# A change to a kernel

A Trainium2 kernel in raw Bass. Each change is traced through the code before it is run; then its result is given, and at the end why.

## The inputs

From the reference program:

~~~python
kernel_name = 'mk_flamingo_gated_d2_seqx_r4_9dbcd0'
~~~

The reference program's inputs, by name, type and shape:

~~~text
x: float32 [8, 512, 256]
ctx_1024: float32 [8, 512, 256]
g_xattn: float32 [2]
g_ffn: float32 [2]
L0_xattn_gamma_media: float32 [256]
L0_xattn_beta_media: float32 [256]
L0_xattn_gamma_lat: float32 [256]
L0_xattn_beta_lat: float32 [256]
L0_xattn_Wq: float32 [256, 1024]
L0_xattn_bq: float32 [1024]
L0_xattn_Wkv: float32 [256, 2048]
L0_xattn_bkv: float32 [2048]
L0_xattn_Wo: float32 [1024, 256]
L0_xattn_bo: float32 [256]
L0_ffn_Wg: float32 [256, 16]
L0_ffn_w1: float32 [16, 256, 1024]
L0_ffn_w2: float32 [16, 1024, 256]
L1_xattn_w_q: float32 [256, 256]
L1_xattn_w_k: float32 [256, 256]
L1_xattn_w_v: float32 [256, 256]
L1_xattn_w_o: float32 [256, 256]
L1_ffn_gate_w: float32 [8, 256]
L1_ffn_gate_bias: float32 [8]
L1_ffn_w1: float32 [8, 512, 256]
L1_ffn_w2: float32 [8, 256, 512]
L1_ffn_w3: float32 [8, 512, 256]
L1_ffn_sw1: float32 [512, 256]
L1_ffn_sw2: float32 [256, 512]
L1_ffn_sw3: float32 [512, 256]
~~~

## The kernel

This version passes the check below. Parts that the changes do not touch are left out, as marked.

~~~python
from contextlib import ExitStack
import numpy as np
import concourse.bass as bass
from concourse import mybir
ALU = mybir.AluOpType
ACT = mybir.ActivationFunctionType
AX = mybir.AxisListType
F32 = mybir.dt.float32
F32R = mybir.dt.float32r
I32 = mybir.dt.int32
P = 128
B, S, D = 8, 512, 256
TB = S // P
NT = B * TB
DC = D // P
BANK = 512
EPS = 1e-5
H0, DH0 = 8, 128
INNER = H0 * DH0
KV0 = 2 * S
KT0 = KV0 // P
def mm3(pe, out, l_hi, l_lo, r_hi, r_lo, start, stop):
    pe.matmul(out, l_hi, r_hi, start=start, stop=False)
    pe.matmul(out, l_hi, r_lo, start=False, stop=False)
    return pe.matmul(out, l_lo, r_hi, start=False, stop=stop)
def known(v, value):
    return isinstance(v, int) and v == value
def flat(ap):
    n = len(ap.shape) - 1
    names = "abcd"[:n]
    return ap.rearrange(f"p {' '.join(names)} -> p ({' '.join(names)})") if n > 1 else ap
def pick(ap, i):
    one = ap[:, i:i + 1] if isinstance(i, int) else ap[:, bass.ds(i, 1)]
    return one.rearrange("p o n -> p (o n)")
def layer0_attention(nc, t_in, K, tg, route, x1_dram, tables, qk_dram):
    ident = K.ident
    with ExitStack() as ctx:
        def sb(name, shape, dt=F32):
            return ctx.enter_context(nc.sbuf_tensor("a_" + name, shape, dt))
        def sem(name):
            return ctx.enter_context(nc.semaphore("a_" + name))
        w_stage = sb("w_stage", [P, 2, 2, DC, DH0])
        wqk = [sb("wqk_hi", [P, 2, 2, DC, DH0], F32R), sb("wqk_lo", [P, 2, 2, DC, DH0], F32R)]
        wv = [sb("wv_hi", [P, DC, INNER], F32R), sb("wv_lo", [P, DC, INNER], F32R)]
        wo = [sb("wo_hi", [P, H0, D], F32R), sb("wo_lo", [P, H0, D], F32R)]
        affine = sb("affine", [P, 4, D])
        bias = sb("bias", [P, H0, 3])
        qk_bias = sb("qk_bias", [P, 2, 2])
        tbo = sb("tbo", [P, D])
        x_in = sb("x_in", [P, 2 * TB, D])
        y = sb("y", [P, 2 * TB, D])
        stats = sb("stats", [P, 2 * TB, 6])
        mv = sb("mv", [P, 2 * TB, 2])
        var = sb("var", [P, 2 * TB])
        rstd = sb("rstd", [P, 2 * TB])
        vtmp = sb("vtmp", [P, TB])
        consts = sb("consts", [P, 4])
        x_acc = route.x_acc
        kvT = [sb("kvT_hi", [P, DC, KV0], F32R), sb("kvT_lo", [P, DC, KV0], F32R)]
        zero = sb("zero", [P, 1024])
        blank = sb("blank", [P, RT, WIDE])
        zT = zero[:].rearrange("p (c n) -> p c n", c=DC)
        qT = [sb("qT_hi", [P, 2, S], F32R), sb("qT_lo", [P, 2, S], F32R)]
        kT = [sb("kT_hi", [P, 2, KV0], F32R), sb("kT_lo", [P, 2, KV0], F32R)]
        v = [sb("v_hi", [P, KT0, 2 * DH0], F32R), sb("v_lo", [P, KT0, 2 * DH0], F32R)]
        neg_max = sb("neg_max", [P, TB])
        row_sum = sb("row_sum", [P, 2, TB])
        inv_sum = sb("inv_sum", [P, 2, TB])
        prob = sb("prob", [P, TB, KV0])
        pT = [sb("pT_hi", [P, KT0, S], F32R), sb("pT_lo", [P, KT0, S], F32R)]
        oT = [sb("oT_hi", [P, S], F32R), sb("oT_lo", [P, S], F32R)]
        pj = ctx.enter_context(nc.psum_tensor("a_pj", [P, 2, BANK], F32))
        ps_s = ctx.enter_context(nc.psum_tensor("a_scores", [P, 2, KV0], F32))
        ps_t = ctx.enter_context(nc.psum_tensor("a_probT", [P, 2, BANK], F32))
        loaded = sem("loaded")
        lat_affine, media_affine, bias_load, tg_load, wv_load, wo_load = (
            sem(name) for name in ("lat_affine", "media_affine", "bias_load", "tg_load", "wv_load", "wo_load"))
        ctx_load = sem("ctx_load")
        cleared, blank_set = sem("cleared"), sem("blank_set")
        w_load = [sem("w_load_A"), sem("w_load_B")]
        w_split = sem("w_split")
        big_hi = sem("big_hi")
# ... lines 83 to 88 stand in the diff
        rstd_ready = sem("rstd_ready")
        y_ready = sem("y_ready")
        pj_full = sem("pj_full")
        pj_out = sem("pj_out")
        hi_done = sem("hi_done")
        s_full = sem("s_full")
        max_done = sem("max_done")
        exp_done = sem("exp_done")
        inv_done = sem("inv_done")
        t_full = sem("t_full")
        t_hi = sem("t_hi")
        t_out = sem("t_out")
        bias_row = sem("bias_row")
        scaled = sem("scaled")
        bn_done = sem("bn_done")
        aggr_done = sem("aggr_done")
        acc_init = sem("acc_init")
        stored = sem("stored")
        (x_d, ctx_d, g_x, g_f, gm, bm, gl, bl, wq_d, bq_d, wkv_d, bkv_d, wo_d, bo_d) = t_in
        xv = x_d.rearrange("b (t p) d -> p b t d", p=P)
        cv = ctx_d.rearrange("b (t p) d -> p b t d", p=P)
        x1v = x1_dram.rearrange("b (t p) d -> p b t d", p=P)
        wq_v = wq_d.rearrange("(c p) (h d) -> p h c d", p=P, d=DH0)
        wk_v = wkv_d[:, 0:INNER].rearrange("(c p) (h d) -> p h c d", p=P, d=DH0)
        wv_v = wkv_d[:, INNER:].rearrange("(c p) n -> p c n", p=P)
        wo_v = wo_d.rearrange("(h p) n -> p h n", p=DH0)
        N_CONST = 2
        wv_in, wo_in = x_acc[:].rearrange("p a t d -> p (a t d)"), prob[:, 2:4, :]
        N_CLEARED = 16 * len(tables) + 256
        def at(v4, i):
            return v4[:, bass.ds(i, 1)].rearrange("p o t d -> p (o t) d")
        FIRST = (("pro", 2), ("pro", 3), ("qk", 0), ("pro", 0), ("pro", 1), ("qk", 1), ("qk", 2))
        def plan(b, hp, par):
            n = 8 * b + 2 * hp + par
            if par == 0:
                steps = "scores0 turn3 qk0 qk1 scores1 fin0 scores2 fin1 turn0 scores3 qk2 v0 turn1 v1 v2 out0 turn2 v3 out1"
            elif hp == 1 and b:
                steps = "scores0 turn3 qk0 zt0 scores1 fin0 scores2 fin1 zt1 turn0 scores3 lg0 qk1 turn1 qk2 out0 turn2 out1"
            elif hp == 2 and b:
                steps = "scores0 turn3 qk0 scores1 fin0 scores2 fin1 cn0 turn0 scores3 qk1 turn1 qk2 out0 turn2 out1"
            elif hp < 3:
                steps = "scores0 turn3 qk0 scores1 fin0 scores2 fin1 turn0 scores3 qk1 turn1 qk2 out0 turn2 out1"
            elif b < B - 1:
                steps = "scores0 turn3 pro2 scores1 pro3 scores2 fin0 scores3 fin1 qk0 turn0 pro0 qk2 turn1 pro1 out0 qk1 turn2 out1"
            else:
                steps = "scores0 turn3 scores1 fin0 scores2 fin1 turn0 scores3 turn1 out0 turn2 out1"
            steps = [(step[:-1], int(step[-1])) for step in steps.split()]
            if n == 0:
                steps = [step for step in steps if step[0] not in ("fin", "out") and step != ("turn", 3)]
            return steps
        def is_use(step):
            return step[0] in ("qk", "v", "out", "pro", "zt", "lg", "cn") or step == ("fin", 1)
        def highs(step):
            return step[0] in ("qk", "v", "pro") or step == ("fin", 1)
        START, HIGH_START, FIN_DONE, OUT_DONE, KEYS_DONE = [7], [7], {}, {}, {0: 7}
        ROUTED = {}
        for n in range(B * H0):
            uses = [step for step in plan(n // 8, n % 8 // 2, n % 2) if is_use(step)]
            if ("qk", 2) in uses:
                KEYS_DONE[n + 1] = START[n] + max(uses.index(("qk", 1)), uses.index(("qk", 2))) + 1
            for use in (("zt", 1), ("lg", 0), ("cn", 0)):
                if use in uses:
                    ROUTED[use, n // 8 - 1] = START[n] + uses.index(use) + 1
            if n:
                FIN_DONE[n - 1] = START[n] + uses.index(("fin", 1)) + 1
                OUT_DONE[n - 1] = START[n] + uses.index(("out", 1)) + 1
            START.append(START[n] + len(uses))
            HIGH_START.append(HIGH_START[n] + sum(highs(use) for use in uses))
        FIN_DONE[B * H0 - 1], OUT_DONE[B * H0 - 1] = START[-1] + 1, START[-1] + 3
        def qk_dst(part, j, par):
            if j == 0:
                return qT[part][:, par]
            return kT[part][:, par, (j - 1) * S:j * S]
        block = ctx.enter_context(nc.Block())
        def batches(eng, pair):
            for b in range(B):
                for hp in range(4):
                    pair(b, hp)
        @block.sync
        def _(sp):
# ... lines 169 to 190 left out
            sp.wait_ge(set_up, 1)
            wide = tables[0].rearrange("(p k r) d -> p k (r d)", p=P, r=1024 // D)
            dma(wide, zero[:].rearrange("p (o n) -> p o n", o=1).to_broadcast([P, wide.shape[1], 1024])).then_inc(cleared, 16)
# ... lines 194 to 197 left out
            for par in range(2):
                for c in range(DC):
                    for empty in (32, 96):
                        q_none = qk_dram[par, 0, c, empty:empty + 16].rearrange("r (j k) n -> r j (k n)", k=2)
                        dma(q_none, zero[0:16].rearrange("p (o n) -> p o n", o=1).to_broadcast([16, 2, 1024])).then_inc(cleared, 16)
                        k_ones = qk_dram[par, 1, c, empty:empty + 16].rearrange("r j (k n) -> r (j k) n", n=P)
                        dma(k_ones, K.ones[0:16].rearrange("p (o n) -> p o n", o=1).to_broadcast([16, 16, P])).then_inc(cleared, 16)
            def batch(b):
                if not known(b, 0):
                    sp.wait_ge(pj_out, OUT_DONE[8 * b - 1])
                    dma(at(x1v, b - 1), x_acc[:, (b - 1) % 2]).then_inc(stored, 16)
# ... lines 209 to 287 left out
        def _(act):
# ... lines 289 to 324 left out
            def exp(n, qt, par):
# ... lines 326 to 328 left out
                a(prob[:, qt, :], ps_s[:, qt % 2, :], ACT.Exp, bias=neg_max[:, qt:qt + 1],
# ... lines 330 to 360 left out
        def _(dve):
# ... lines 362 to 366 left out
            def use_bank(use, u, k, bank, n, par, b):
# ... lines 368 to 377 left out
                    lo(flat(v[1][:, 2 * j:2 * j + 2, :]), src, flat(v[0][:, 2 * j:2 * j + 2, :])).then_inc(pj_out, 1)
                elif kind == "pro":
                    c, half = j % 2, j // 2
                    span = slice(half * S, (half + 1) * S)
                    lo(kvT[1][:, c, span], src, kvT[0][:, c, span]).then_inc(pj_out, 1)
                elif kind == "out":
                    if j == 0:
                        dve.wait_ge(pj_out, u)
                        dve.wait_ge(acc_init, (n - 1) // 8 + 1)
                        dve.wait_ge(inv_done, n)
                    for t in range(2):
                        tile = x_acc[:, (n - 1) // 8 % 2, 2 * j + t]
                        last = ve.scalar_tensor_tensor(tile, src[:, t * D:(t + 1) * D], inv_sum[:, 1 - par, 2 * j + t:2 * j + t + 1], tile, ALU.mult, ALU.add)
                    last.then_inc(pj_out, 1)
                elif kind == "zt":
                    if n // 8 == 1 and j == 0:
                        dve.wait_ge(cleared, N_CLEARED)
                    ve.tensor_copy(zT[:, j], src).then_inc(pj_out, 1)
                elif kind == "lg":
                    ve.tensor_copy(flat(route.logits[:]), src[:, 0:TB * E0]).then_inc(pj_out, 1)
                elif kind == "cn":
                    ve.tensor_copy(flat(route.counts[:]), src[:, 0:2 * TB * E0]).then_inc(pj_out, 1)
                else:
                    lo(oT[1][:], src, oT[0][:]).then_inc(pj_out, 1)
            def set_qk_bias(h, par):
                ve.tensor_copy(qk_bias[:, par, :], pick(bias[:], h)[:, 0:2]).then_inc(qk_bias_set, 1)
            def prob_low(n, qt):
                for half in range(2):
                    dve.wait_ge(t_hi, 8 * n + 2 * qt + half + 1)
                    dst = pT[1][:, 4 * half:4 * half + 4, qt * P:(qt + 1) * P]
                    src = pT[0][:, 4 * half:4 * half + 4, qt * P:(qt + 1) * P]
                    lo(dst, ps_t[:, half, :].rearrange("p (k q) -> p k q", k=4), src).then_inc(t_out, 1)
            def row_max(n, qt):
                dve.wait_ge(s_full, 4 * n + qt + 1)
                ve.tensor_reduce(neg_max[:, qt:qt + 1], ps_s[:, qt % 2, :], AX.X, ALU.max, negate=True).then_inc(max_done, 1)
            def invert_sums(n, par):
                dve.wait_ge(exp_done, 4 * n + 4)
                ve.reciprocal(inv_sum[:, par, :], row_sum[:, par, :]).then_inc(inv_done, 1)
            def first_statistics(half):
                done, tiles = 4 * (1 - half), slice(half * TB, half * TB + TB)
                for t in range(half * TB, half * TB + TB):
                    ve.bn_stats(stats[:, t, :], x_in[:, t, :]).then_inc(bn_done, 1)
                for i in range(TB):
                    dve.wait_ge(bn_done, done + i + 1)
                    ve.bn_aggr(mv[:, half * TB + i, :], stats[:, half * TB + i, :]).then_inc(aggr_done, 1)
                dve.wait_ge(aggr_done, done + TB)
                spread = flat(mv[:, tiles, 1:2])
                ve.tensor_scalar(var[:, tiles], spread, EPS, None, ALU.add).then_inc(stats_ready, 1)
            def statistics(b, part):
                T = 2 * TB
                if part == 0:
                    dve.wait_ge(x_load, 16 * b + 16)
                    dve.wait_ge(ctx_load, 16 * b + 16)
                for t in ((0, 1, 2), (3, 4, 5), (6, 7))[part]:
                    if t:
                        dve.wait_ge(bn_done, T * b + t)
                    ve.bn_stats(stats[:, t, :], x_in[:, t, :]).then_inc(bn_done, 1)
                    if t:
                        ve.bn_aggr(mv[:, t - 1, :], stats[:, t - 1, :]).then_inc(aggr_done, 1)
                if part < 2:
                    return
                dve.wait_ge(bn_done, T * b + T)
                dve.wait_ge(aggr_done, T * b + T - 1)
                ve.tensor_scalar(var[:, 0:T - 1], flat(mv[:, 0:T - 1, 1:2]), EPS, None, ALU.add).then_inc(stats_ready, 1)
                ve.bn_aggr(mv[:, T - 1, :], stats[:, T - 1, :]).then_inc(aggr_done, 1)
                dve.wait_ge(aggr_done, T * b + T)
                ve.tensor_scalar(var[:, T - 1:], flat(mv[:, T - 1:, 1:2]), EPS, None, ALU.add).then_inc(stats_ready, 1)
            def normalise(b, tiles):
                for t in tiles:
                    gamma = affine[:, 2 * (t // TB)]
                    ve.scalar_tensor_tensor(y[:, t, :], x_in[:, t, :], mv[:, t, 0:1], gamma, ALU.subtract, ALU.mult).then_inc(scaled, 1)
                dve.wait_ge(rstd_ready, b + 2 if b else 2 - tiles[0] // TB)
                for t in tiles:
                    dve.wait_ge(scaled, 8 * b + (t + TB) % 8 + 1)
                    beta = affine[:, 2 * (t // TB) + 1]
                    ve.scalar_tensor_tensor(y[:, t, :], y[:, t, :], rstd[:, t:t + 1], beta, ALU.mult, ALU.add).then_inc(y_ready, 1)
            def init_acc(b):
                if b == 0:
                    dve.wait_ge(big_lo, 1)
                if b >= 2:
# ... lines 458 to 463 stand in the diff
            dve.wait_ge(ctx_load, 16)
            first_statistics(0)
            dve.wait_ge(lat_affine, 32)
            normalise(0, (4, 5, 6, 7))
            dve.wait_ge(bias_load, 48)
            ve.tensor_scalar(bias[:, :, 0:1], bias[:, :, 0:1], DH0 ** -0.5, None, ALU.mult).then_inc(set_up, 1)
            dve.wait_ge(set_up, 2)
            set_qk_bias(0, 0)
            dve.wait_ge(media_affine, 32)
            normalise(0, (0, 1))
            for u in range(2):
                use_bank(FIRST[u], u, u, u % 2, -1, 1, 0)
            normalise(0, (2, 3))
            for u in range(2, 7):
                use_bank(FIRST[u], u, u, u % 2, -1, 1, 0)
            dve.wait_ge(bias_row, 1)
            dve.wait_ge(loaded, 16 * N_CONST)
            ve.tensor_tensor(tbo[:], tbo[:], ps_t[:, 0, 0:D], ALU.add).then_inc(set_up, 1)
            dve.wait_ge(big_hi, 3)
            dve.wait_ge(set_up, 3)
            ve.tensor_scalar(tbo[:], tbo[:], tg[:, 0:1], None, ALU.mult).then_inc(set_up, 1)
            dve.wait_ge(set_up, 4)
            def step(b, hp, par):
                n = 8 * b + 2 * hp + par
                u, k = START[n], HIGH_START[n]
                if n < 8 * B - 1:
                    set_qk_bias((n + 1) % H0, 1 - par)
                if n:
                    invert_sums(n - 1, 1 - par)
                ahead = b < B - 1
                late = None
                for kind, j in plan(b, hp, par):
                    if kind == "pro" and j > 1:
                        late = (kind, j)
                        continue
                    if kind == "scores":
                        row_max(n, j)
                        if late:
                            use_bank(late, u, k, u % 2, n, par, b + 1)
                            u, k = u + 1, k + highs(late)
                            late = None
                    elif kind == "turn":
                        prob_low(n - (j == 3), j)
                    elif is_use((kind, j)):
                        use_bank((kind, j), u, k, u % 2, n, par, b + 1)
                        u, k = u + 1, k + highs((kind, j))
                    at, after = (hp, par), (kind, j)
                    if n == 0 and after == ("scores", 0):
                        ve.tensor_tensor(flat(wv[1][:]), wv_in, flat(wv[0][:]).bitcast(F32), ALU.subtract).then_inc(big_lo, 1)
                    elif n == 0 and after == ("scores", 1):
                        ve.scalar_tensor_tensor(flat(wo[1][:]), flat(wo_in), tg[:, 0:1], flat(wo[0][:]).bitcast(F32), ALU.mult, ALU.subtract).then_inc(big_lo, 1)
                    if after == ("scores", 1):
                        if at == (0, 0):
                            init_acc(b)
                        elif at == (0, 1) and b:
                            route_measure(route, dve, b - 1)
                        elif at == (1, 0) and ahead:
                            statistics(b + 1, 0)
                        elif at == (1, 1) and ahead:
                            statistics(b + 1, 2)
                        elif at == (2, 0) and b:
                            dve.wait_ge(pj_out, ROUTED[("lg", 0), b - 1])
                            route_relate(route, dve, b - 1)
                        elif at == (2, 1) and ahead:
                            normalise(b + 1, (4, 5))
                        elif at == (3, 0):
                            if ahead:
                                normalise(b + 1, (0, 1))
                            if b:
                                dve.wait_ge(pj_out, ROUTED[("cn", 0), b - 1])
                                route_add_up(route, dve, b - 1)
                    elif after == ("scores", 2):
                        if at == (0, 1) and b:
                            route_normalise(route, dve, b - 1)
                        elif at == (1, 0) and ahead:
                            statistics(b + 1, 1)
                        elif at == (2, 0) and b:
                            route_number(route, dve, b - 1)
                            route_choose(route, dve, b - 1)
                        elif at == (2, 1) and ahead:
# ... lines 544 to 563 left out
        def _(pe):
# ... lines 565 to 630 left out
            def turn(n, qt):
                pe.wait_ge(exp_done, 4 * n + qt + 1)
                for half in range(2):
# ... lines 634 to 636 left out
                    for k in range(4):
                        kt = 4 * half + k
                        last = t.transpose(ps_t[:, half, k * P:(k + 1) * P], prob[:, qt, kt * P:(kt + 1) * P], ident[:])
# ... lines 640 to 697 left out
def normalise_and_score(nc, name, x_dram, wg_d, E, K, mv, z, x, ffn, logits):
    with ExitStack() as ctx:
        def sb(n, shape, dt=F32):
            return ctx.enter_context(nc.sbuf_tensor(name + n, shape, dt))
        def sem(n):
            return ctx.enter_context(nc.semaphore(name + n))
# ... lines 704 to 844 left out
class Route:
    def __init__(self, nc, ctx, K, tg, z, x_acc, wg_d, rows_d, route_row, route_w):
        def sb(name, shape, dt=F32):
            return ctx.enter_context(nc.sbuf_tensor("r_" + name, shape, dt))
        def sem(name):
            return ctx.enter_context(nc.semaphore("r_" + name))
        self.nc, self.K, self.tg, self.z, self.x_acc, self.wg_d, self.rows_d = nc, K, tg, z, x_acc, wg_d, rows_d
# ... lines 852 to 865 left out
def route_measure(r, dve, b):
    ve, x = r.nc.vector, r.x_acc[:, b % 2]
# ... lines 868 to 875 left out
def route_normalise(r, dve, b):
    x = r.x_acc[:, b % 2]
# ... lines 878 to 884 left out
    ve = r.nc.vector
# ... lines 886 to 889 left out
    ve = r.nc.vector
# ... lines 891 to 895 left out
    ve = r.nc.vector
# ... lines 897 to 908 left out
    ve = r.nc.vector
# ... lines 910 to 914 left out
    ve, tiles = r.nc.vector, slice(TB * b, TB * b + TB)
# ... lines 916 to 925 left out
    ve, tiles = r.nc.vector, slice(TB * b, TB * b + TB)
# ... lines 927 to 964 left out
def layer0_experts(nc, route, x1_dram, d_in, w1_d, w2_d, d_out, K):
    with ExitStack() as ctx:
        def sb(name, shape, dt=F32):
            return ctx.enter_context(nc.sbuf_tensor("e_" + name, shape, dt))
        def sem(name):
            return ctx.enter_context(nc.semaphore("e_" + name))
        def psum(name, banks):
            return ctx.enter_context(nc.psum_tensor("e_" + name, [P, banks, BANK], F32))
# ... lines 973 to 1003 left out
        def _(sp):
# ... lines 1005 to 1020 left out
            nc.sync.dma_start(x1v[:, B - 1], route.x_acc[:, (B - 1) % 2]).then_inc(x1_stored, 16)
# ... lines 1022 to 1181 left out
def layer1_attention(nc, x1_dram, ctx_d, wqT_d, wkT_d, wvT_d, woT_d, route_row, route_w, d_out, tg, x3_dram, result_mv, qk_dram, K):
    with ExitStack() as ctx:
        def sb(name, shape, dt=F32):
            return ctx.enter_context(nc.sbuf_tensor("c_" + name, shape, dt))
        def sem(name):
            return ctx.enter_context(nc.semaphore("c_" + name))
        prob = sb("prob", [P, KT1, 2, S])
        spare = prob[:].rearrange("p k o n -> p (k o) n")
# ... lines 1190 to 1219 left out
        w_load, w_hi, w_lo, set_up, cleared = (sem(n) for n in ("w_load", "w_hi", "w_lo", "set_up", "cleared"))
# ... lines 1221 to 1355 left out
        def _(pool):
# ... lines 1357 to 1379 left out
            def prob_low(n, kt):
                pool.wait_ge(hi_act, 3 * n + kt)
                g.tensor_tensor(flat(pT[1][:, kt - 1]), flat(prob[:, kt]), flat(pT[0][:, kt - 1]).bitcast(F32), ALU.subtract).then_inc(lo_pool, 1)
# ... lines 1383 to 1410 left out
        def _(act):
# ... lines 1412 to 1442 left out
            def exp(n, kt):
# ... lines 1444 to 1448 left out
                a(flat(prob[:, kt]), flat(ps_s[:]), ACT.Exp).then_inc(exp_done, 1)
            def prob_high(n, kt):
# ... lines 1451 to 1453 left out
                a(flat(pT[0][:, kt - 1]), flat(prob[:, kt]), ACT.Copy).then_inc(hi_act, 1)
# ... lines 1455 to 1526 left out
        def _(dve):
# ... lines 1528 to 1597 left out
            ve.memset(v_cols[:].bitcast(F32), 0.0).then_inc(set_up, 1)
            dve.wait_ge(set_up, 1)
            ve.memset(ones[:, :, 64:65], 1.0)
            ve.memset(ones[:, :, 2 * VW - 1:2 * VW], 1.0).then_inc(cleared, 1)
            for kind in range(2):
                for odd in range(2):
                    dve.wait_ge(w_hi, 2 * kind + odd + 1)
                    high, low = by_column(w_qk[0], kind, odd), by_column(w_qk[1], kind, odd)
                    if kind:
                        scaled_row = by_row(kind, odd)
                        ve.tensor_scalar(scaled_row, scaled_row, DH1 ** -0.5, None, ALU.mult).then_inc(set_up, 1)
                        dve.wait_ge(set_up, odd + 2)
# ... lines 1610 to 1692 left out
        def _(pe):
# ... lines 1694 to 1785 left out
            def first_values(n):
# ... lines 1787 to 1791 left out
                for odd in range(2):
                    last = t_.matmul(ps_v[0:VW, n % 2], window(n, 0, odd).bitcast(F32), prob[:, 0, odd], start=odd == 0, stop=False)
# ... lines 1794 to 1892 left out
def layer1_gate(nc, x3_dram, result_mv, wg_d, bias_d, K, tg, z, acc, ffn, rows, weight, tile_expert):
    with ExitStack() as ctx:
        def sb(name, shape, dt=F32):
            return ctx.enter_context(nc.sbuf_tensor("g_" + name, shape, dt))
        def sem(name):
            return ctx.enter_context(nc.semaphore("g_" + name))
# ... lines 1899 to 1980 left out
class SharedWeights:
    def __init__(self, nc, ctx, shared):
        def sem(name):
            return ctx.enter_context(nc.semaphore("m_" + name))
# ... lines 1985 to 1989 left out
def layer1_experts(nc, K, w1_d, w3_d, w2_d, ffn, z, acc, rows, weight, tile_expert, tg, rows_in, sums, out_dram):
    with ExitStack() as ctx:
        def sb(name, shape, dt=F32):
            return ctx.enter_context(nc.sbuf_tensor("m_" + name, shape, dt))
        def sem(name):
            return ctx.enter_context(nc.semaphore("m_" + name))
# ... lines 1996 to 2307 left out
class Constants:
    def __init__(self, nc, ctx):
        def sb(name, shape, dt=F32):
            return ctx.enter_context(nc.sbuf_tensor("k_" + name, shape, dt))
# ... lines 2312 to 2314 left out
        self.before = sb("before", [P, P])
# ... lines 2316 to 2335 left out
def flamingo(nc, t_in, out):
    with ExitStack() as ctx:
# ... lines 2338 to 2346 left out
        with ExitStack() as routed:
            route_row = routed.enter_context(nc.sbuf_tensor("route_row", [P, NT], I32))
            route_w = routed.enter_context(nc.sbuf_tensor("route_w", [P, NT], F32))
            with ExitStack() as routing:
                x_acc = routing.enter_context(nc.sbuf_tensor("x_acc", [P, 2, TB, D], F32))
                z = routing.enter_context(nc.sbuf_tensor("z0", [P, TB, D], F32))
                route = Route(nc, routing, K, tg, z, x_acc, t_in["L0_ffn_Wg"], rows0_in, route_row, route_w)
# ... lines 2354 to 2384 left out
~~~

## The check

Each version is built for the chip and then run in the instruction-level simulator with its race detector on. The run must end, and the outputs must be finite and agree with the reference within bounds. A version can fail by a data race, a semaphore race, a deadlock, NaN or inf, wrong values, a read of memory that it has not written, or a refusal by the build. The simulator fills memory that was never written with NaN and refuses most reads of bytes that still belong to an earlier tile. The race detector takes semaphore waits and drains, with what follows from them, as order. Queue order serves between TensorE's matmuls and transposes, except in the row-tile case below; on another engine it does not order a compute instruction's write after an earlier compute instruction's read, whatever the distance. It also counts as data races, when nothing orders them, two engines on one PSUM bank and 32-partition quadrant, reads included; two matmuls from different row tiles of one tiling mode into one bank and quadrant; and two Pool instructions in which different Q7 cores both read or both write the same 16 partitions, the cores being counted from each operand's start partition. A wait on an engine's compute instruction covers its earlier compute instructions. Most reads of SBUF or PSUM bytes last written under another tensor's name are refused, padding included.

## Change 1, to the kernel above

~~~diff
--- before.py
+++ after.py
@@ -83,6 +83,7 @@
         big_lo = sem("big_lo")
         pool_step = sem("pool_step")
         set_up = sem("set_up")
+        xx = sem("xx")
         qk_bias_set = sem("qk_bias_set")
         x_load = sem("x_load")
         stats_ready = sem("stats_ready")
@@ -458,6 +459,8 @@
                     dve.wait_ge(stored, 16 * (b - 1))
                 ve.tensor_tensor(x_acc[:, b % 2], x_in[:, TB:, :], tbo[:].rearrange("p (o d) -> p o d", o=1).to_broadcast([P, TB, D]), ALU.add).then_inc(acc_init, 1)
             ve.memset(zero[:], 0.0).then_inc(set_up, 1)
+            dve.wait_ge(set_up, 1)
+            ve.transpose(x_acc[:, 0].rearrange('p t d -> p (t d)'), zero[:]).then_inc(xx, 1)
             route_clear(route, dve)
             dve.wait_ge(x_load, 16)
             first_statistics(1)
~~~

### Trace

1. The diff, in order.
   - Hunk one adds a semaphore `xx` (named `a_xx`) between `set_up` and `qk_bias_set`.
   - Hunk two, in the Vector program of layer 0, adds `dve.wait_ge(set_up, 1)` after the memset of `zero`. It then adds `ve.transpose` from `zero[:]` ([128, 1024] F32) into `x_acc[:, 0]` viewed as [128, 1024], with `.then_inc(xx, 1)`. `route_clear` follows.

2. Does the new semaphore disturb another one? `a_xx` is a fresh name, and its one increment is the transpose's. No printed line waits on it. It takes one of the 256 semaphores of a NeuronCore. The total cannot be formed from the printed lines, and growth is one. Nothing fails here on the printed code.

3. Can the new wait block? `ve.memset(zero[:], 0.0).then_inc(set_up, 1)` stands just before it on the same engine. The other printed increments of this `set_up` are the bias `tensor_scalar` (to 2), the `tbo` add (to 3) and the `tbo` multiply (to 4), all later on Vector. Value 1 therefore means the memset finished. The wait passes, and the transpose reads written zeros under the name `zero`.

4. Is the operand shape legal? `x_acc` is [P, 2, TB, D] = [128, 2, 4, 256]. Index 0 leaves [128, 4, 256], and the rearrange gives [128, 1024] F32, equal to `zero`. Both dimensions divide by 32: 128 = 4·32 and 1024 = 32·32. The Trainium skill's VectorE page gives this engine a transpose in 32×32 blocks, SBUF to SBUF. Both tensors start at partition 0. It does not say that 4-byte elements are refused. Every output element is zero, whatever the block placement. No refusal follows from the printed lines.

5. Do the reads of `zero` conflict? The sync queue waits `set_up` 1 and then reads `zero` by DMA for the clears, so these are reads beside a read. The later write `ve.tensor_copy(zT[:, j], src)` comes in batch 1. Before it Vector has passed `dve.wait_ge(set_up, 2)`, whose increment belongs to a Vector instruction after the transpose, and such a wait covers earlier instructions. That read is closed off.

6. Who else uses `x_acc[:, 0]` early? The deciding alias is `wv_in, wo_in = x_acc[:].rearrange("p a t d -> p (a t d)"), prob[:, 2:4, :]`. `wv_in` is [128, 2048], the size of `wv` ([P, DC, INNER] = 2·1024), and columns 0 to 1023 are exactly the transpose's destination. So `x_acc` is the landing area of the raw value weights, brought in by a DMA that signals `wv_load`. In step n = 0, after `scores0`, Vector computes `wv[1] = wv_in - wv[0]`, and another program makes `wv[0]` from the same bytes.

7. Is the DMA that fills `wv_in` ordered against the transpose? Its line is among those left out. Two orders would avoid a race: the load waits for the transpose, or the transpose waits for the load.
   - The second is absent. Before the transpose Vector waits only on `set_up` 1, its own memset. Nothing there names `wv_load`.
   - The first would need a wait on `xx`, which has no waiter in the diff, or on some later Vector increment such as `set_up` 2 or `y_ready`. The passing code had no need for one, as `x_acc` had no earlier Vector writer. A wait on `set_up` 1, such as the sync queue's, is reached before the transpose starts and orders nothing against it.

8. The timing by hand: the memset and transpose are nearly the first Vector instructions, while weight loads are issued at kernel start. The DMA writes 128 × 8 KiB = 1 MiB into `x_acc`; Vector writes the lower 4 KiB of each partition in the same period. These are two unordered writes. The second half, `x_acc[:, 1]`, is untouched by the transpose.

9. Do values suffer too? If the transpose lands after the load, half of the value weights (c = 0, 1024 columns) become zero. The result would then be wrong; if it lands before, the load covers it. That consequence ranks after the race.

10. Later users: `init_acc(0)` waits `big_lo` 1 and writes `x_acc[:, 0]` from Vector, after the `set_up` waits of 2, 3 and 4, which cover the transpose. That write is ordered. `route_clear` is not printed in full, and it needs nothing from the added lines.

11. Weighing: semaphore, shape, source and later rewrites hold. The transpose's write over the `wv_in` staging bytes has no edge to the weight DMA in the printed lines. The remaining doubt is a left-out wait that delays the load behind later Vector work. The forecast is a data race on `x_acc[:, 0]`, met before any wrong value is compared.

Verdict before the run: it fails with a data race (chance of passing: 6 in 100).

### Result

The version failed with a data race.

~~~text
RaceCondition: Single-core race (core 0)
WRITE(x_acc) without proper synchronization with prior op WRITE(x_acc) which is DVE instruction #2, but this WRITE is only synchronized with DVE instructions through #0. The current op is SDMA packets on HWDGE queue of Activation (qActDynamicHW) engines 0,1,2,3,4,5,6,7,8,9,10,11,12,13,14,15 (#2 on engine 0).
Prior Instruction I-3699 : DVE StreamTranspose wait:S[a_set_up]>=1 out=[dt.float32@x_acc_set:[[2048, 128], [1, 1024]]] in=[dt.float32@a_zero_set:[[1024, 128], [1, 1024]]]  update:S[a_xx]++1
Current Instruction I-988 : ACT DMACopy out=[dt.float32@x_acc_set:[[2048, 128], [1024, 2], [1, 1024]]] in=[dt.float32@L0_xattn_Wkv_in_set+1024:[[2048, 128], [262144, 2], [1, 1024]]] queue=qActDynamicHW mode=Copy oob_is_err=True cce_op=AluOpType.bypass single_packet=False ant_dge_precooked=True  update:S[a_wv_load]+=16
~~~

## Trying a fix

Steps 6 to 8 found this: I-3699, the transpose, is DVE #2; the `wv_load` DMA I-988 knows DVE only through #0. The repair must write after the staged weights' last use. `init_acc(0)`, already past `big_lo` 1, does so; an `xx` wait there orders its add.

~~~diff
--- before.py
+++ after.py
@@ -456,4 +456,6 @@
                 if b == 0:
                     dve.wait_ge(big_lo, 1)
+                    ve.transpose(x_acc[:, 0].rearrange('p t d -> p (t d)'), zero[:]).then_inc(xx, 1)
+                    dve.wait_ge(xx, 1)
                 if b >= 2:
                     dve.wait_ge(stored, 16 * (b - 1))
@@ -461,5 +463,4 @@
             ve.memset(zero[:], 0.0).then_inc(set_up, 1)
             dve.wait_ge(set_up, 1)
-            ve.transpose(x_acc[:, 0].rearrange('p t d -> p (t d)'), zero[:]).then_inc(xx, 1)
             route_clear(route, dve)
             dve.wait_ge(x_load, 16)
~~~

The transpose now writes the bytes that the passing `tensor_tensor` wrote, at the same point, so it inherits that write's order after the load and its readers. The wait on `xx` orders the add after it, and the read of `zero` before the `zt` copies of batch 1. The add overwrites all the zeros, so values stay. No tensor or semaphore is added. A small risk remains in left-out readers of `x_acc`. Chance of passing: 93 in 100.

The patched version passed the check.

The run confirms that the later transpose, with its `xx` wait, meets no race and leaves the results within bounds; it was not run on a chip. The patch cures the fault. The kept `set_up` 1 wait is now more than the transpose needs, since Vector later waits for `set_up` 2. "The repair must write after the staged weights' last use" is too strict: transposing before the load, with the load waiting on `xx`, would also order the writes.

## Why change 1 failed

The check's rule decides: a Vector instruction and a DMA that write the same bytes need an order that comes from semaphore waits or drains and what follows from them. In the passing kernel the first printed Vector write of `x_acc`, in `init_acc(0)`, follows `dve.wait_ge(big_lo, 1)`, so no early one met the load. A chip has the same hazard: the Trainium skill's architecture overview calls unsynchronised access to the same memory real. Zeros landing last would erase the c = 0 value weights (not run).

The trace in hindsight. The forecast was right. Steps 6 and 7, which decide the case, hold: the alias and the missing edge. Step 7 rested on the left-out DMA line, and the message settles the doubt in step 11 about a load held back behind later Vector work. Step 6's "another program makes `wv[0]`" and step 10's remark that `route_clear` "needs nothing from the added lines" concern unprinted code. The loss of values in step 9 was not run; the patched version writes `x_acc[:, 0]` only after the subtraction that consumes the staged weights, so it lacks that fault.

To carry over. When an instruction is added that writes an existing buffer, list every alias of that buffer, weight staging included, and find what orders the new write against every other access of those bytes, the DMA that fills them included. A wait on the writer's own previous instruction does not by itself give an order against that DMA.
